# A change to a kernel

A Trainium2 kernel in raw Bass. Each change is traced through the code before it is run; then its result is given, and at the end why.

## The inputs

The reference program's inputs, by name, type and shape:

~~~text
x: float32 [16, 64, 256]
ctx_2048: float32 [16, 1601, 256]
itok_BxS_0_1023: int32 [16, 64]
L0_xattn_W_kvc: float32 [256, 64]
L0_xattn_W_dq: float32 [256, 96]
L0_xattn_W_uq: float32 [96, 2048]
L0_xattn_W_qr: float32 [96, 1024]
L0_xattn_W_uk: float32 [64, 2048]
L0_xattn_W_kr: float32 [64, 64]
L0_xattn_W_uv: float32 [64, 2048]
L0_xattn_W_o: float32 [2048, 256]
L0_attn_Wq: float32 [256, 256]
L0_attn_Wk: float32 [256, 256]
L0_attn_Wv: float32 [256, 256]
L0_attn_Wo: float32 [256, 256]
L0_ffn_w_router: float32 [8, 256]
L0_ffn_wg: float32 [8, 640, 256]
L0_ffn_wu: float32 [8, 640, 256]
L0_ffn_wd: float32 [8, 256, 640]
L0_ffn_sg: float32 [2, 640, 256]
L0_ffn_su: float32 [2, 640, 256]
L0_ffn_sd: float32 [2, 256, 640]
~~~

## The kernel

This version passes the check below. Parts that the changes do not touch are left out, as marked.

~~~python
from contextlib import ExitStack
import numpy as np
import concourse.bass as bass
from concourse import mybir
F32 = mybir.dt.float32
BF16 = mybir.dt.bfloat16
I32 = mybir.dt.int32
U32 = mybir.dt.uint32
ALU = mybir.AluOpType
ACT = mybir.ActivationFunctionType
AX = mybir.AxisListType
P = 128
B, LQ, D = 16, 64, 256
LK = 1601
T = B * LQ
NT = T // P
KT = D // P
TB = P // LQ
H, HD, KVC, QC, R = 16, 128, 64, 96, 64
NP_ = H // 2
LOOKBACK = 8
NEG = -1e30
XSCALE = float(1.0 / np.sqrt(np.float32(HD + R)))
EPS = 1e-5
DH = D // H
SSCALE = 1.0 / LQ ** 0.5
E, TOPK, I, NSH = 8, 2, 640, 2
IC = I // P
CA = 3 * P
WX = KT * 2 * I + IC * D
NU = (T * TOPK + E * (P - 1)) // P
# ... lines 32 to 38 stand in the diff
HEAD = {"reload": 32, "stats": 3, "power": 1, "norm": 1, "xT": 1, "xT_out": 1, "qc": 1, "qc_out": 1,
        "y": 1, "y_out": 1, "rotate": 2, "qT": 1, "qT_out": 1}
CHUNK = {"ctx": 64, "window": 4, "kv": 1, "kv_out": 1, "krotate": 2, "kT": 1, "kT_out": 1}
for _b in range(TB):
    CHUNK |= {f"scores{_b}": 1, f"max{_b}": 4, f"exp{_b}": 1, f"pT{_b}": 1, f"pT_out{_b}": 1,
              f"values{_b}": 1, f"sum{_b}": 2}
# ... lines 45 to 50 stand in the diff
def build(nc, dram):
    with ExitStack() as ctx:
        def sb(name, shape, dt=F32):
            return ctx.enter_context(nc.sbuf_tensor(name, shape, dt))
# ... lines 55 to 72 stand in the diff
            at = [0]
            def cut(*shape):
                n = int(np.prod(shape))
                part = store[:, at[0]:at[0] + n]
                at[0] += n
                letters = "abcd"[:len(shape)]
                return part.rearrange(f"p ({' '.join(letters)}) -> p {' '.join(letters)}",
                                      **dict(zip(letters[1:], shape[1:])))
            return cut
        cut = carve(w_shared[:].rearrange("p e n -> p (e n)"))
        w_uq, w_uk, w_uv, w_o = cut(H, QC), cut(H, KVC), cut(H, KVC), cut(H, D)
# ... lines 84 to 92 stand in the diff
        a_wv = cut_b(KT, D)
        a_wo = cut_b(2, D)
        x_sb = sb("x_sb", [P, NT, D])
        bn = sb("bn", [P, 6])
        mv1 = sb("mv1", [P, 2])
        eps = sb("eps", [P, 2])
        xr = sb("xr", [P, D])
        mv = sb("mv", [P, NT, 2])
        rstd = sb("rstd", [P, NT])
        xn = sb("xn", [P, D])
        xnT = sb("xnT", [P, KT, P])
        qcT = sb("qcT", [QC, P])
        ctxT = cut_b(TB, KT, P)
# ... lines 106 to 123 left out
        pr = cut_b(NP_, TB, LQ)
        srec = sb("srec", [P, NP_, TB])
        On = ctxT[:, 0].rearrange("p k t -> p (k t)").rearrange("p (b n c) -> p b n c", b=TB, n=NP_)
        OT = ctxT[:, 1].rearrange("p h (b q) -> p h b q", b=TB)
        seg_row_i = Pb[0:1, 0].rearrange("p n k -> p (n k)").bitcast(I32)
        seg_row = Pb[0:1, 1].rearrange("p n k -> p (n k)")
        far = sb("far", [1, 4])
        far_i = sb("far_i", [1, 1], I32)
        top_s = sb("top_s", [P, TB, NP_])
        new_s = sb("new_s", [P, TB, NP_])
        fade = sb("fade", [P, TB, NP_])
        g_mv = sb("g_mv", [P, 2])
        g_rstd = sb("g_rstd", [P, 1])
# ... lines 137 to 149 stand in the diff
        score = sb("score", [P, NT, E])
        rest = sb("rest", [P, NT, E])
        pref = sb("pref", [P, NT, E])
        pick = sb("pick", [P, TOPK, NT, E])
# ... lines 154 to 169 left out
        zeros = sil[:, 0:NU * D // ZC]
        dist = xT_all[:, :, 0, :]
        acc = xn3[:].rearrange("p n d -> p (n d)")[:, 0:TB * NP_ * (KVC + 1)].rearrange(
            "p (b n c) -> p b n c", b=TB, n=NP_)
        gdist = xT_all[:, 0, 0, :]
        prT = xn3[:].rearrange("p n d -> p (n d)")[:, 0:NP_ * P].rearrange("p (n t) -> p n t", n=NP_)
        hid = sb("hid", [P, I])
        kT = hid[:, 0:KT * P].rearrange("p (k t) -> p k t", k=KT)
# ... lines 178 to 180 left out
        names = """tiles_sent row_in far_ready g_step moe_in zero_set zeroed ws_in wr_in late_in c_xn3 c_xT_ps c_xT lg_ps lg e_done
            picked_done rank_ps slots_done scattered xs_in uxT_ps uxT ga_ps gb_ps sil_a sil_b hid_a hid_b
            hT_ps hT_a hT_b y_ps y_done y_out out_ready""".split()
        (tiles_sent, row_in, far_ready, g_step, moe_in, zero_set, zeroed, ws_in, wr_in, late_in, c_xn3, c_xT_ps, c_xT, lg_ps, lg, e_done,
         picked_done, rank_ps, slots_done, scattered, xs_in, uxT_ps, uxT, ga_ps, gb_ps, sil_a, sil_b, hid_a, hid_b,
         hT_ps, hT_a, hT_b, y_ps, y_done, y_out, out_ready) = [sem(n) for n in names]
        gathered = [sem(f"gathered{i}") for i in range(NT)]
        names = """const_in x_in wk_in wv_in wo_in aw_in ctx_in win_ready dve_step pool_step
            absorb_q_ps absorb_q absorb_k_ps absorb_k absorb_m_ps absorb_m
            mv_ready rstd_ready xn_ready xT_ps xT_done qc_ps qc_done kv_ps kv_raw ylat_ps qlat
            yrope_ps yrope_used qrope krope kT_ps kT_done qt_lo_ps qt_lo qt_hi_ps qt_hi kvx
            s_ps sub_done p_done pt_ps pt_done u_ps un_done ut_ps ut_done proj_ps x2_done ones_set
            bxn bT_ps bxT_done bq_ps bqm bkv_ps bk_done bv_done bs_ps bs_used bmax bsub bp_done bpt_ps
            bpt_done bo_ps bon bot_done bproj_ps x3_done out_done""".split()
        S = {n: sem(n) for n in names}
        (const_in, x_in, wk_in, wv_in, wo_in, aw_in, ctx_in, win_ready, dve_step, pool_step,
         absorb_q_ps, absorb_q, absorb_k_ps, absorb_k, absorb_m_ps, absorb_m,
         mv_ready, rstd_ready, xn_ready, xT_ps, xT_done, qc_ps, qc_done, kv_ps, kv_raw, ylat_ps, qlat,
         yrope_ps, yrope_used, qrope, krope, kT_ps, kT_done, qt_lo_ps, qt_lo, qt_hi_ps, qt_hi, kvx,
         s_ps, sub_done, p_done, pt_ps, pt_done, u_ps, un_done, ut_ps, ut_done, proj_ps, x2_done, ones_set,
         bxn, bT_ps, bxT_done, bq_ps, bqm, bkv_ps, bk_done, bv_done, bs_ps, bs_used, bmax, bsub, bp_done, bpt_ps,
         bpt_done, bo_ps, bon, bot_done, bproj_ps, x3_done, out_done) = [S[n] for n in names]
        block = ctx.enter_context(nc.Block())
        OC = TB * (2 * DH + 1)
        def bank(b, n=1, cols=512):
            return ps[:, b, 0:cols] if n == 1 else ps[:, b:b + n, 0:cols]
        class Stage:
            def __init__(self, eng, part, name, tile, chunk=0):
                base = {"HEAD": 0, "CHUNK": HEAD_STEPS, "TAIL": HEAD_STEPS + CHUNKS * CHUNK_STEPS}[part]
                self.table = {"HEAD": HEAD, "CHUNK": CHUNK, "TAIL": TAIL}[part]
                self.eng, self.steps = eng, self.table[name]
                self.base = tile * TILE_STEPS + chunk * CHUNK_STEPS + (base + before_stage(self.table, name))
                self.done = 0
                if not isinstance(self.base, int) or self.base > 0:
                    eng.wait_ge(g_step, self.base)
            def step(self, ins):
                self.done += 1
                ins.then_inc(g_step, 1)
                self.eng.wait_ge(g_step, self.base + self.done)
# ... lines 220 to 222 left out
        def chunks(eng, do):
            with eng.Fori(0, CHUNKS - 1) as c:
                do(c, False)
            do(CHUNKS - 1, True)
        def general(eng, tile):
            eng.wait_ge(far_ready, 1)
# ... lines 229 to 235 stand in the diff
        def after(eng, s, count):
            if not isinstance(count, int) or count > 0:
# ... lines 238 to 262 stand in the diff
            slots_flat = dram["x_slots"].rearrange("(p r) d -> p (r d)", p=P)
            n = NU * D // ZC
            for c in range(ZC):
                sp.dma_start(slots_flat[:, c * n:(c + 1) * n], zeros).then_inc(zeroed, 16)
            sp.wait_ge(absorb_m, 1)
            sp.dma_start(w_shared[:], dram["w_shared"]).then_inc(ws_in, 16)
            for e in range(E // 4):
                sp.dma_start(w_routed[:, e, :], dram["w_routed"][e]).then_inc(wr_in, 16)
            def g_tile(i):
                x = dram["x"].rearrange("(n p) d -> n p d", p=P)[i]
                sp.dma_start(xr[:], x).then_inc(g_step, 16)
                sp.dma_start(x_sb[:, i, :], x).then_inc(g_step, 16)
                def g_chunk(c, last):
                    Stage(sp, "CHUNK", "ctx", i, c)
                    rows = slice(LAST, LK) if last else bass.ds(c * P, P)
# ... lines 278 to 280 left out
                    sp.dma_start(gtab[:, 0, :], dram["rope_c_all"][rows, :]).then_inc(g_step, 16)
                    sp.dma_start(gtab[:, 1, :], dram["rope_s_all"][rows, :]).then_inc(g_step, 16)
                chunks(sp, g_chunk)
                sp.wait_ge(g_step, i * TILE_STEPS + TILE_STEPS)
                sp.sem_inc(tiles_sent, 1)
            general(sp, g_tile)
            sp.wait_ge(x2_done, NT)
            sp.wait_ge(win_ready, 1)
            for e in range(E // 2, E):
                sp.dma_start(w_routed[:, e, :], dram["w_routed"][e]).then_inc(late_in, 16)
            sp.wait_ge(x3_done, NT)
            for e in range(E // 4, E // 2):
                sp.dma_start(w_routed[:, e, :], dram["w_routed"][e]).then_inc(late_in, 16)
            def load_slots(u):
                after(sp, uxT_ps, u)
                sp.dma_start(xs[:], x_slots[u]).then_inc(xs_in, 16)
            def store_slots(u):
                sp.wait_ge(y_done, NA + u + 1)
                sp.dma_start(y_slots[u], y_sb[:]).then_inc(y_out, 16)
            x_slots = dram["x_slots"].rearrange("(u p) d -> u p d", p=P)
            y_slots = dram["y_slots"].rearrange("(u p) d -> u p d", p=P)
            sp.wait_ge(scattered, 16 * TOPK * NT)
# ... lines 303 to 309 left out
            for i in range(NT):
                sp.wait_ge(out_ready, i + 1)
                sp.dma_start(dram["out"].rearrange("(n p) d -> n p d", p=P)[i], x_sb[:, i, :]).then_inc(out_done, 16)
            sp.wait_ge(out_done, 16 * NT)
        @block.gpsimd
        def _(pool):
            steps = [0]
            def link(ins):
                steps[0] += 1
                ins.then_inc(pool_step, 1)
                pool.wait_ge(pool_step, steps[0])
            pool.memset(zeros, 0.0).then_inc(zero_set, 1)
            pool.memset(half[:], -0.5).then_inc(ones_set, 1)
            pool.memset(eps[:, 0:1], 0.0).then_inc(ones_set, 1)
            pool.memset(eps[:, 1:2], EPS).then_inc(ones_set, 1)
            pool.memset(kv_ext[:], 1.0).then_inc(ones_set, 1)
            pool.memset(v_ext, 0.0).then_inc(ones_set, 1)
            pool.wait_ge(ones_set, 5)
            for b in range(TB):
                pool.memset(v_ext[b * LQ:(b + 1) * LQ, :, :, b, 2 * DH:], 1.0).then_inc(ones_set, 1)
            pool.wait_ge(ones_set, 7)
# ... lines 331 to 340 stand in the diff
                    stage.end(pool.tensor_tensor(g_rstd[:], g_mv[:, 1:2], half[:, 0:1], ALU.pow))
            general(pool, g_tile)
            def b_subtract(i):
                pool.wait_ge(bmax, i + 1)
                s = sc.rearrange("p n b k -> p (n b) k")
                pool.tensor_tensor(s, s, smx[:].unsqueeze(2).to_broadcast([P, NP_ * TB, LQ]), ALU.subtract).then_inc(bsub, 1)
# ... lines 347 to 353 stand in the diff
            pool.wait_ge(zeroed, 16 * ZC)
            for k in range(TOPK):
                for i in range(NT):
                    pool.indirect_dma_start(dram["x_slots"], bass.IndirectOffsetOnAxis(ap=slot_i[:, k, i:i + 1], axis=0),
                                            xn3[:, i, :], None).then_inc(scattered, 16)
            pool.wait_ge(y_out, 16 * NU)
            pool.wait_ge(scattered, 16 * TOPK * NT)
            for i in range(NT):
                if i >= NA:
                    pool.wait_ge(uxT, NU + i + 1)
                for k in range(TOPK):
                    pool.indirect_dma_start(got[k][:, i, :], None, dram["y_slots"],
                                            bass.IndirectOffsetOnAxis(ap=slot_i[:, k, i:i + 1], axis=0)).then_inc(gathered[i], 16)
        @block.vector
        def _(dve):
            steps = [0, 0]
            def link(ins, base=0):
                steps[0] += 1
                ins.then_inc(dve_step, 1)
                dve.wait_ge(dve_step, base + steps[0])
            def join(i, link_, b, done):
                link_(dve.tensor_tensor(xr[:], x_sb[:, i, :], ps[:, b, 0:D], ALU.add))
                link_(dve.bn_stats(bn[:], xr[:]))
# ... lines 377 to 389 stand in the diff
            lo, hi = slice(0, hr), slice(hr, R)
            def normed(i, count, dst, used_sem, signal, used):
                dve.wait_ge(rstd_ready, count)
                after(dve, used_sem, used)
                dve.tensor_scalar(dst[:], x_sb[:, i, :], mv[:, i, 0:1], rstd[:, bass.ds(i, 1)],
                                  ALU.subtract, ALU.mult).then_inc(signal, 1)
            def rotate_k(tc, nc_, ts, ns):
                dve.tensor_tensor(Ktok[:, :, KVC:], kr_raw[:], tables(tc, nc_, TB), ALU.mult)
                dve.tensor_tensor(kr_t[:, :, lo], kr_raw[:, :, hi], tables(ts, ns, TB, lo), ALU.mult)
                return dve.tensor_tensor(kr_t[:, :, hi], kr_raw[:, :, lo], tables(ts, ns, TB, hi), ALU.mult)
            def rotate_q():
                y = ps[:, 2:4, :].rearrange("p b (h r) -> p (b h) r", r=R)
                dve.tensor_tensor(Qtok[:, :, KVC:], y, tables(rope_c, 0, H), ALU.mult)
# ... lines 403 to 408 left out
            def front_k(i, link_):
                dve.wait_ge(kv_raw, i + 1)
                after(dve, kT_ps, i)
                link_(rotate_k(rope_c, 1, rope_s, 1))
                dve.tensor_tensor(Ktok[:, :, KVC:], Ktok[:, :, KVC:], kr_t[:], ALU.add).then_inc(krope, 1)
            def front_q(i):
                dve.wait_ge(yrope_ps, i + 1)
                after(dve, qt_hi_ps, i)
                rotate_q().then_inc(yrope_used, 1)
                dve.wait_ge(yrope_used, i + 1)
                dve.tensor_tensor(Qtok[:, :, KVC:], Qtok[:, :, KVC:], qr_t, ALU.add).then_inc(qrope, 1)
            def front_qt(i):
                dve.wait_ge(qt_lo_ps, i + 1)
                dve.tensor_copy(QT[:, :, 0:8, :].rearrange("p b h q -> p h b q"),
                                ps[:, 0:2, :].rearrange("p n (h b q) -> p (n h) b q", b=TB, q=LQ)).then_inc(qt_lo, 1)
            def softmax_in(i, b, link_):
# ... lines 425 to 429 left out
                dve.tensor_tensor(Pb[:, b], s, nmx[:, b, :].unsqueeze(2).to_broadcast([P, NP_, P]),
# ... lines 431 to 437 left out
                                  ALU.mult).then_inc(un_done, 1)
            def residual(i, link_):
                dve.wait_ge(proj_ps, i + 1)
# ... lines 441 to 447 stand in the diff
                softmax_in(i, 1, link_)
                if ahead:
                    front_k(i + 1, link_)
                values_out(i, 0, link_)
                if ahead:
                    front_q(i + 1)
                values_out(i, 1, link_)
# ... lines 455 to 467 stand in the diff
            link(dve.tensor_reduce(far[:, 1:2], seg_row, AX.X, ALU.min))
# ... lines 469 to 477 stand in the diff
            with dve.Fori(1, NT - 1) as i:
                n = [0]
                def in_loop(ins):
                    n[0] += 1
                    ins.then_inc(dve_step, 1)
                    dve.wait_ge(dve_step, (i - 1) * K + (base + n[0]))
# ... lines 484 to 488 left out
            def g_tile(i):
                stage = Stage(dve, "HEAD", "stats", i)
# ... lines 491 to 501 left out
                def g_chunk(c, last):
# ... lines 503 to 514 left out
                    for b in range(TB):
# ... lines 516 to 527 left out
                        stage.end(dve.tensor_tensor(a, a, u, ALU.add))
# ... lines 529 to 531 left out
                stage.end(dve.tensor_tensor(Un, acc[:, :, :, 0:KVC], rec[:].unsqueeze(3).to_broadcast([P, TB, NP_, KVC]),
                                            ALU.mult))
                stage = Stage(dve, "TAIL", "join", i)
                stage.step(dve.tensor_tensor(xr[:], x_sb[:, i, :], ps[:, 7, 0:D], ALU.add))
                stage.step(dve.bn_stats(bn[:], xr[:]))
                dve.tensor_tensor(x_sb[:, i, :], x_sb[:, i, :], ps[:, 7, 0:D], ALU.add)
                stage.step(dve.bn_aggr(mv1[:], bn[:]))
                stage.end(dve.tensor_tensor(g_mv[:], mv1[:], eps[:], ALU.add))
                stage = Stage(dve, "TAIL", "keep", i)
# ... lines 541 to 546 stand in the diff
                for j in range(4):
                    last = dve.tensor_scalar(qm[:, :, :, j, :], q, hmask[:, j:j + 1], None, ALU.mult)
                last.then_inc(bqm, 1)
            def b_maximum(i):
                dve.wait_ge(bs_ps, i + 1)
                after(dve, bp_done, i)
                s = ps[:, 0:2, :].rearrange("p r (a k) -> p (r a) k", k=LQ)
                f = sc.rearrange("p n b k -> p (n b) k")
                dve.tensor_tensor(f, s, tril[:].unsqueeze(1).to_broadcast([P, NP_ * TB, LQ]), ALU.mult).then_inc(bs_used, 1)
                dve.wait_ge(bs_used, i + 1)
                dve.tensor_reduce(smx[:], f, AX.X, ALU.max).then_inc(bmax, 1)
            def values_of(rows):
                return ps[rows, 6:8, 0:NP_ // 2 * OC].rearrange("p g (n b c) -> p g n b c", n=NP_ // 2, b=TB)
            def b_divide(i, link_):
                dve.wait_ge(bo_ps, i + 1)
                link_(dve.reciprocal(srec[:].rearrange("p (g n) b -> p g n b", g=2), values_of(slice(0, P))[:, :, :, :, 2 * DH]))
                for h in range(2):
                    q = slice(LQ * h, LQ * h + LQ)
                    for b in range(TB):
                        o = values_of(q)[:, :, :, b, DH * h:DH * h + DH]
                        last = dve.tensor_tensor(On[q, b].rearrange("p (g n) c -> p g n c", g=2), o,
                                                 srec[q, :, b].rearrange("p (g n) -> p g n", g=2).unsqueeze(3).to_broadcast(
                                                     [LQ, 2, NP_ // 2, DH]), ALU.mult)
                last.then_inc(bon, 1)
            def b_residual(i, link_):
                dve.wait_ge(bproj_ps, i + 1)
# ... lines 573 to 579 stand in the diff
                    b_maximum(i + 1)
# ... lines 581 to 588 stand in the diff
            b_body(0, link, True, True, False)
            b_body(1, link, True, True, False)
            base = steps[0]
            K = 4
            with dve.Fori(2, NT - 2) as i:
                n = [0]
                def in_loop(ins):
                    n[0] += 1
                    ins.then_inc(dve_step, 1)
                    dve.wait_ge(dve_step, (i - 2) * K + (base + n[0]))
                b_body(i, in_loop, True, True, True)
                assert n[0] == K, n[0]
            steps[0] = base + K * (NT - 4)
            b_body(NT - 2, link, False, True, True)
            b_body(NT - 1, link, False, False, True)
            b_residual(NT - 2, link)
# ... lines 605 to 615 stand in the diff
            dve.tensor_scalar(logit[:].rearrange("p n e -> p (n e)"), ps[:, 4, 0:NT * E], -1.0, 87.0,
                              ALU.mult, ALU.min).then_inc(lg, 1)
            every = [P, NT, E]
            def over(t):
# ... lines 620 to 626 stand in the diff
            src = score
            for k in range(TOPK):
                link(dve.tensor_reduce(top[:, k, :], src[:], AX.X, ALU.max))
                link(dve.tensor_tensor(pref[:], src[:], over(top[:, k, :]), ALU.is_equal))
                link(dve.tensor_tensor(pref[:], pref[:], along(rank[:]), ALU.mult))
                link(dve.tensor_reduce(first[:], pref[:], AX.X, ALU.max))
                link(dve.tensor_tensor(pick[:, k], pref[:], over(first[:]), ALU.is_equal))
                if k == 0:
                    link(dve.scalar_tensor_tensor(rest[:], pick[:, 0], -2.0, score[:], ALU.mult, ALU.add))
                    src = rest
            link(dve.tensor_tensor(picked[:], pick[:, 0], pick[:, 1], ALU.add))
            dve.tensor_reduce(mine[:], picked[:].rearrange("p n e -> p e n"), AX.X, ALU.add).then_inc(picked_done, 1)
            link(dve.tensor_tensor(total[:], top[:, 0, :], top[:, 1, :], ALU.add))
# ... lines 640 to 670 left out
            def shared_out(i, routed):
                dve.wait_ge(y_ps, i + (routed + 1))
                dve.tensor_tensor(x_sb[:, i, :], x_sb[:, i, :], ps[:, 6, 0:D], ALU.add).then_inc(y_done, 1)
# ... lines 674 to 708 left out
            with dve.Fori(NA, NT - 2) as i:
                shared_tile(i, NU)
            for i in range(NA - 1):
                combine(i)
            shared_tile(NT - 2, NU)
            for i in range(NA - 1, NT - 2):
                combine(i)
            n = NT * NSH + NU - 2
# ... lines 717 to 719 left out
            unit_T(n + 1)
            shared_out(NT - 1, NU)
            dve.wait_ge(y_done, NT + NU)
# ... lines 723 to 732 stand in the diff
            act.copy(w_k[:, :, KVC:], ps[:, 0, 0:KT * R].rearrange("p (k r) -> p k r", r=R)).then_inc(absorb_k, 1)
            act.wait_ge(absorb_q_ps, 1)
            act.copy(w_q[:, 0].rearrange("p h c -> p (h c)"), ps[0:QC, 2:4, :].rearrange("p b n -> p (b n)")).then_inc(absorb_q, 1)
            def lat_at():
                return ps[:, 0:2, :].rearrange("p b (h c) -> p (b h) c", c=KVC)
            def qT_at(b):
                return ps[:, b:b + 2, :].rearrange("p n (h b q) -> p (n h) b q", b=TB, q=LQ)
            def kv_at():
                return ps[:, 2, 0:TB * (KVC + R)].rearrange("p (b c) -> p b c", b=TB)
            def kT_at():
                return ps[:, 2, 0:TB * P].rearrange("p (b t) -> p b t", t=P)
            def uT_at(b):
                return ps[:, 4 + 2 * b, :].rearrange("p (j h q) -> p j h q", j=NP_ // 2, h=2)
            def xT_out(i):
                act.wait_ge(xT_ps, i + 1)
                act.copy(xnT[:], ps[:, 0, 0:D].rearrange("p (k t) -> p k t", t=P)).then_inc(xT_done, 1)
            def qc_kv_out(i):
                act.wait_ge(qc_ps, i + 1)
                act.copy(qcT[:], ps[0:QC, 1, 0:P]).then_inc(qc_done, 1)
# ... lines 752 to 773 left out
            def pt_out(i, b):
                act.wait_ge(pt_ps, TB * i + b + 1)
                act.copy(PT[:, b], two(4 + 2 * b)).then_inc(pt_done, 1)
            def ut_out(i, b):
                act.wait_ge(ut_ps, TB * i + b + 1)
                act.copy(UT[:, :, :, b * LQ:(b + 1) * LQ], uT_at(b)).then_inc(ut_done, 1)
# ... lines 780 to 835 left out
            def b_xT_out(i):
                act.wait_ge(bT_ps, i + 1)
                act.copy(xnT[:], ps[:, 2, 0:D].rearrange("p (k t) -> p k t", t=P)).then_inc(bxT_done, 1)
            def b_OT_out(i):
                act.wait_ge(bT_ps, i + 4)
                act.copy(OT.rearrange("p h b q -> p b h q"),
                         ps[:, 2, D:2 * D].rearrange("p (b h q) -> p b h q", b=TB, h=2)).then_inc(bot_done, 1)
            def b_k_out(i):
                act.wait_ge(bkv_ps, i + 1)
                act.copy(kT, ps[:, 3, 0:KT * P].rearrange("p (k t) -> p k t", t=P)).then_inc(bk_done, 1)
            def b_v_out(i, parity):
                after(act, bo_ps, i - 1)
                for b in range(TB):
                    rows = slice(b * LQ, (b + 1) * LQ)
# ... lines 850 to 855 left out
            def b_step(i, parity, ahead, next_, behind):
# ... lines 857 to 861 left out
                act.copy(prT, two(4)).then_inc(bpt_done, 1)
# ... lines 863 to 942 left out
        def _(pe):
            def transpose(out, src):
                return pe.transpose(out, src, ident[:])
# ... lines 946 to 975 left out
            def scores_work(b, half_, window):
                at = ps[:, 4 + 2 * b + half_, :]
# ... lines 978 to 1003 left out
            def xT(i):
                pe.wait_ge(xn_ready, i + 1)
                after(pe, qt_lo, i)
                xT_work().then_inc(xT_ps, 1)
# ... lines 1008 to 1010 left out
            def kv(i):
                pe.wait_ge(ctx_in, (i + 1) * (16 * TB))
# ... lines 1013 to 1044 left out
            def values(i, b):
                pe.wait_ge(pt_done, TB * i + b + 1)
                pe.wait_ge(kvx, i + 1)
                values_work(b).then_inc(u_ps, 1)
# ... lines 1049 to 1054 left out
            def body(i, ahead, behind):
# ... lines 1056 to 1072 left out
                values(i, 1)
                if ahead:
                    k_T(i + 1)
                    q_T(i + 1, 0, qt_lo_ps)
                values_T(i, 1)
                if ahead:
# ... lines 1079 to 1086 stand in the diff
            for h in range(H):
                last = pe.matmul(ps[0:QC, 2 + h // 8, (h % 8) * KVC:(h % 8 + 1) * KVC], w_uq[:, h, :], w_uk[:, h, :],
                                 start=True, stop=True)
# ... lines 1090 to 1092 left out
            qc(0)
            pe.wait_ge(absorb_q, 1)
            kv(0)
# ... lines 1096 to 1102 stand in the diff
                    for p in range(2):
                        head = 4 * j + 2 * p + h
                        last = pe.matmul(ps[KVC * p:KVC * (p + 1), 4 + n // 2, (n % 2) * D:(n % 2 + 1) * D],
                                         w_uv[:, head, :], w_o[:, head, :], start=True, stop=True)
# ... lines 1107 to 1111 left out
            pe.wait_ge(win_ready, 1)
# ... lines 1113 to 1146 left out
            def b_transposes(x, o):
# ... lines 1148 to 1151 left out
                if x is not None:
                    pe.wait_ge(bxn, x + 1)
# ... lines 1154 to 1156 left out
                last.then_inc(bT_ps, 1)
            def b_qkv(i):
# ... lines 1159 to 1166 left out
                tall(a_wq, 2).then_inc(bq_ps, 1)
# ... lines 1168 to 1173 left out
            def b_scores(i):
# ... lines 1175 to 1177 left out
                for r in range(2):
                    rows = slice(64 * r, 64 * r + 64)
# ... lines 1180 to 1203 left out
            def b_project(i):
                pe.wait_ge(bot_done, i + 1)
                for h in range(2):
                    last = pe.matmul(ps[:, 5, 0:D], OT[:, h], a_wo[:, h, :], start=h == 0, stop=h == 1)
                last.then_inc(bproj_ps, 1)
            def b_step(i, parity, ahead, next_, behind):
# ... lines 1210 to 1212 left out
                b_probs_T(i)
                if ahead:
                    b_qkv(i + 2)
# ... lines 1216 to 1222 stand in the diff
            b_scores(0)
            b_qkv(1)
            b_step(0, 0, True, True, False)
# ... lines 1226 to 1235 left out
            for g in range(NT // 2):
                pe.wait_ge(c_xn3, 2 * g + 2)
                for i in (2 * g, 2 * g + 1):
                    for k in range(KT):
# ... lines 1240 to 1246 stand in the diff
                    for k in range(KT):
                        last = pe.matmul(ps[:, 4, i * E:(i + 1) * E], xT_all[:, i, k, :], w_router[:, k, :],
                                         start=k == 0, stop=k == KT - 1)
            last.then_inc(lg_ps, 1)
            def ranks():
                pe.wait_ge(picked_done, 1)
                flat = picked[:].rearrange("p n e -> p (n e)")
                pe.matmul(ps[:, 7, 0:NT * E], before[:], flat, start=True, stop=False)
                for ago in range(1, NT):
                    pe.matmul(ps[:, 7, ago * E:NT * E], ones[:], flat[:, 0:(NT - ago) * E], start=False, stop=ago == NT - 1)
                pe.matmul(ps[:, 7, NT * E:(NT + 1) * E], ones[:], mine[:], start=True, stop=True).then_inc(rank_ps, 1)
            def gate_up(w, signal, lo, hi, banks):
# ... lines 1259 to 1351 left out
            pe.wait_ge(uxT, NA + NU + 1)
# ... lines 1353 to 1355 left out
            pe.wait_ge(y_done, NA + NU - 1)
# ... lines 1357 to 1363 left out
def rope_tables():
    half = R // 2
    inv = (np.float32(1.0) / np.float32(10000.0) ** (np.arange(half, dtype=np.float32) / np.float32(half))).astype(np.float32)
    ang = np.arange(LK, dtype=np.float32)[:, None] * inv
    c, s = np.cos(ang), np.sin(ang)
    return np.concatenate([c, c], 1).astype(np.float32), np.concatenate([-s, s], 1).astype(np.float32)
def constants():
    cos, sin = rope_tables()
    part = np.arange(P)
    pos = part % LQ
    two = lambda t: np.stack([t[pos], t[:P]], 1)
    sel = np.zeros((P, TB, P), np.float32)
    for b in range(TB):
# ... lines 1377 to 1391 stand in the diff
    }
def laid_out(inputs):
    a = {k: np.asarray(v) for k, v in inputs.items()}
    g = lambda n: a["L0_xattn_" + n]
    s = lambda n: a["L0_attn_" + n]
    rows = lambda w: w.reshape(KT, P, -1).transpose(1, 0, 2)
    heads = lambda w, n: w.reshape(n, H, HD).transpose(2, 1, 0)
    def expert(gate, up, down):
        n = gate.shape[0]
# ... lines 1401 to 1427 stand in the diff
    for name in ("x_slots", "y_slots"):
        dram[name] = nc.dram_tensor(name, (NU * P, D), F32, kind="Internal").ap()
    dram["out"] = nc.dram_tensor("out_0_dram", (T, D), F32, kind="ExternalOutput").ap()
    build(nc, dram)
    r = run_bass_kernel_spmd(nc, [arrays], core_ids=[0])
    return r.results[0]["out_0_dram"].reshape(B, LQ, D)
~~~

## The check

Each version is built for the chip and then run in the instruction-level simulator with its race detector on. The run must end, and the outputs must be finite and agree with the reference within bounds. A version can fail by a data race, a semaphore race, a deadlock, NaN or inf, wrong values, a read of memory that it has not written, or a refusal by the build. The simulator fills memory that was never written with NaN and refuses most reads of bytes that still belong to an earlier tile. The race detector takes semaphore waits and drains, with what follows from them, as order. Queue order serves between TensorE's matmuls and transposes, except in the row-tile case below; on another engine it does not order a compute instruction's write after an earlier compute instruction's read, whatever the distance. It also counts as data races, when nothing orders them, two engines on one PSUM bank and 32-partition quadrant, reads included; two matmuls from different row tiles of one tiling mode into one bank and quadrant; and two Pool instructions in which different Q7 cores both read or both write the same 16 partitions, the cores being counted from each operand's start partition. A wait on an engine's compute instruction covers its earlier compute instructions. Most reads of SBUF or PSUM bytes last written under another tensor's name are refused, padding included.

## Change 1, to the kernel above

~~~diff
--- before.py
+++ after.py
@@ -32,7 +32,7 @@
 ZC = 16
 NA = NT // 2
 UA = NA * NSH
-WARM_UP = 26
+WARM_UP = 12
 CHUNKS = -(-LK // P)
 LAST = LK - P
 SEEN = (CHUNKS - 1) * P - LAST
@@ -45,6 +45,9 @@
 TAIL = {"divide": 2, "uT": 1, "uT_out": 1, "project": 1, "join": 4, "power2": 1, "keep": 1}
 HEAD_STEPS, CHUNK_STEPS, TAIL_STEPS = (sum(x.values()) for x in (HEAD, CHUNK, TAIL))
 TILE_STEPS = HEAD_STEPS + CHUNKS * CHUNK_STEPS + TAIL_STEPS
+PACK_A = {"ident": P, "rope_c": 2 * R, "rope_s": 2 * R, "sel": TB * P // 2, "keypos": P, "seg": NT}
+PACK_B = {"tril": LQ, "hmask": 4, "w_router": KT * E, "ones": P, "before": P, "rank": E, "upto": E * E, "steps_of": E,
+          "unit_no": NU}
 def before_stage(part, name):
     keys = list(part)
     return sum(part[k] for k in keys[:keys.index(name)])
@@ -55,18 +58,22 @@
         def sem(name):
             return ctx.enter_context(nc.semaphore(name))
         ps = ctx.enter_context(nc.psum_tensor("ps", [P, 8, 512], F32))
-        ident = sb("ident", [P, P])
-        rope_c = sb("rope_c", [P, 2, R])
-        rope_s = sb("rope_s", [P, 2, R])
-        sel = sb("sel", [P, TB, P], BF16)
-        tril = sb("tril", [P, LQ])
-        hmask = sb("hmask", [P, 4])
-        keypos = sb("keypos", [P, P])
+        consts_a = sb("consts_a", [P, sum(PACK_A.values())])
+        consts_b = sb("consts_b", [P, sum(PACK_B.values())])
+        def packed(store, table, name):
+            at = before_stage(table, name)
+            return store[:, at:at + table[name]]
+        ident = packed(consts_a, PACK_A, "ident")
+        rope_c = packed(consts_a, PACK_A, "rope_c").rearrange("p (n r) -> p n r", n=2)
+        rope_s = packed(consts_a, PACK_A, "rope_s").rearrange("p (n r) -> p n r", n=2)
+        sel = packed(consts_a, PACK_A, "sel").bitcast(BF16).rearrange("p (b t) -> p b t", b=TB)
+        keypos = packed(consts_a, PACK_A, "keypos")
+        seg_i = packed(consts_a, PACK_A, "seg").bitcast(I32)
+        tril = packed(consts_b, PACK_B, "tril")
+        hmask = packed(consts_b, PACK_B, "hmask")
         half = sb("half", [P, NT])
-        seg_i = sb("seg_i", [P, NT], I32)
         seg = sb("seg", [P, NT])
         win = sb("win", [P, NT, P], BF16)
-        w_dq = sb("w_dq", [P, KT, QC])
         w_shared = sb("w_shared", [P, NSH, WX])
         w_routed = sb("w_routed", [P, E, WX])
         def carve(store):
@@ -84,9 +91,10 @@
         cut = carve(w_routed[:, E // 2:, :].rearrange("p e n -> p (e n)"))
         w_q = cut(2, H, KVC)[0:QC]
         cut_b = carve(w_routed[:, E // 4:E // 2, :].rearrange("p e n -> p (e n)"))
-        w_kvcT = sb("w_kvcT", [KVC, D])
-        w_kr = sb("w_kr", [KVC, R])
-        w_k = sb("w_k", [P, KT, KVC + R])
+        w_kT = sb("w_kT", [KVC, D + R])
+        w_kvcT, w_kr = w_kT[:, 0:D], w_kT[:, D:]
+        w_kd = sb("w_kd", [P, KT, KVC + R + QC])
+        w_k, w_dq = w_kd[:, :, 0:KVC + R], w_kd[:, :, KVC + R:]
         w_m = cut(NP_, D)
         a_wq = cut_b(KT, D)
         a_wk = cut_b(KT, D)
@@ -137,13 +145,13 @@
         segc = sb("segc", [P, 1])
         gwin = sb("gwin", [P, P], BF16)
         gtab = sb("gtab", [P, 2, R])
-        w_router = sb("w_router", [P, KT, E])
-        ones = sb("ones", [P, P])
-        before = sb("before", [P, P])
-        rank = sb("rank", [P, E])
-        upto = sb("upto", [P, E, E])
-        steps_of = sb("steps_of", [P, E])
-        unit_no = sb("unit_no", [P, NU])
+        w_router = packed(consts_b, PACK_B, "w_router").rearrange("p (k e) -> p k e", k=KT)
+        ones = packed(consts_b, PACK_B, "ones")
+        before = packed(consts_b, PACK_B, "before")
+        rank = packed(consts_b, PACK_B, "rank")
+        upto = packed(consts_b, PACK_B, "upto").rearrange("p (e f) -> p e f", e=E)
+        steps_of = packed(consts_b, PACK_B, "steps_of")
+        unit_no = packed(consts_b, PACK_B, "unit_no")
         xn3 = sb("xn3", [P, NT, D])
         xT_all = sb("xT_all", [P, NT, KT, P])
         logit = sb("logit", [P, NT, E])
@@ -229,7 +237,7 @@
             flag = eng.value_load(far_i[0:1, 0:1], min_val=0, max_val=2)
             with eng.If(flag > 0):
                 eng.wait_ge(x2_done, NT)
-                eng.wait_ge(rstd_ready, NT + 1)
+                eng.wait_ge(rstd_ready, NT + 2)
                 with eng.Fori(0, NT) as i:
                     tile(i)
                 eng.wait_ge(g_step, NT * TILE_STEPS)
@@ -238,25 +246,20 @@
                 eng.wait_ge(s, count)
         @block.sync
         def _(sp):
-            for dst, src in ((w_uq[:], dram["w_uq"]), (w_uk[:], dram["w_uk"]),
-                             (w_kvcT[:], dram["w_kvcT"]), (w_kr[:], dram["w_kr"]),
-                             (w_k[:, :, 0:KVC], dram["w_kvc"]), (w_dq[:], dram["w_dq"]),
-                             (w_q[:, 1], dram["w_qr"])):
-                sp.dma_start(dst, src).then_inc(wk_in, 16)
+            sp.dma_start(w_shared[:].rearrange("p e n -> p (e n)")[:, 0:H * (QC + KVC)], dram["w_uqk"]).then_inc(wk_in, 16)
+            sp.dma_start(w_kT[:], dram["w_kT"]).then_inc(wk_in, 16)
+            sp.dma_start(w_kd[:], dram["w_kd"]).then_inc(wk_in, 16)
+            sp.dma_start(w_q[:, 1], dram["w_qr"]).then_inc(wk_in, 16)
             def load_ctx(i):
                 after(sp, kv_ps, i)
                 for b in range(TB):
                     sp.dma_start(ctxT[:, b], dram["ctxT"][TB * i + b].rearrange(
                         "(k p) n -> p k n", p=P)[:, :, 0:P]).then_inc(ctx_in, 16)
             load_ctx(0)
-            sp.dma_start(w_uv[:], dram["w_uv"]).then_inc(wv_in, 16)
-            sp.dma_start(w_o[:], dram["w_o"]).then_inc(wo_in, 16)
-            sp.dma_start(seg_row_i, dram["seg_row"]).then_inc(row_in, 16)
-            for dst, src in ((w_router, "w_router"), (ones, "ones"), (before, "before"), (rank, "rank"),
-                             (upto, "upto"), (steps_of, "steps_of"), (unit_no, "unit_no")):
-                sp.dma_start(dst[:], dram[src]).then_inc(moe_in, 16)
-            for dst, src in ((a_wq, "a_wq"), (a_wk, "a_wk"), (a_wv, "a_wv"), (a_wo, "a_wo")):
-                sp.dma_start(dst[:], dram[src]).then_inc(aw_in, 16)
+            sp.dma_start(w_shared[:].rearrange("p e n -> p (e n)")[:, H * (QC + KVC):H * (QC + 2 * KVC + D)], dram["w_uvo"]
+                         ).then_inc(wv_in, 16)
+            sp.dma_start(consts_b[:], dram["consts_b"]).then_inc(moe_in, 16)
+            sp.dma_start(w_routed[:, E // 4, 0:4 * KT * D], dram["a_w"]).then_inc(aw_in, 16)
             with sp.Fori(1, NT) as i:
                 load_ctx(i)
             sp.wait_ge(zero_set, 1)
@@ -331,10 +334,11 @@
             def rstd_of(i, count):
                 pool.wait_ge(mv_ready, count)
                 pool.tensor_tensor(rstd[:, bass.ds(i, 1)], mv[:, i, 1:2], half[:, 0:1], ALU.pow).then_inc(rstd_ready, 1)
-            pool.wait_ge(mv_ready, 1)
-            pool.tensor_tensor(rstd[:], mv[:, :, 1], half[:], ALU.pow).then_inc(rstd_ready, 1)
+            rstd_of(0, 1)
+            pool.wait_ge(mv_ready, 2)
+            pool.tensor_tensor(rstd[:, 1:], mv[:, 1:, 1], half[:, 1:], ALU.pow).then_inc(rstd_ready, 1)
             with pool.Fori(0, NT) as i:
-                rstd_of(i, i + 2)
+                rstd_of(i, i + 3)
             def g_tile(i):
                 for part, name in (("HEAD", "power"), ("TAIL", "power2")):
                     stage = Stage(pool, part, name, i)
@@ -347,7 +351,7 @@
             with pool.Fori(0, NT) as i:
                 b_subtract(i)
             for lo, hi in ((0, NT - 2), (NT - 2, NT)):
-                pool.wait_ge(mv_ready, NT + 1 + hi)
+                pool.wait_ge(mv_ready, NT + 2 + hi)
                 pool.tensor_tensor(rstd[:, lo:hi], mv[:, lo:hi, 1], half[:, lo:hi], ALU.pow).then_inc(rstd_ready, 1)
             pool.wait_ge(slots_done, 1)
             pool.wait_ge(c_xn3, NT)
@@ -377,13 +381,13 @@
                 dve.tensor_tensor(x_sb[:, i, :], x_sb[:, i, :], ps[:, b, 0:D], ALU.add).then_inc(done, 1)
                 link_(dve.bn_aggr(mv1[:], bn[:]))
                 dve.tensor_tensor(mv[:, i, :], mv1[:], eps[:], ALU.add).then_inc(mv_ready, 1)
+            def stats(i):
+                link(dve.bn_stats(bn[:], x_sb[:, i, :]))
+                link(dve.bn_aggr(mv1[:], bn[:]))
+                return dve.tensor_tensor(mv[:, i, :], mv1[:], eps[:], ALU.add)
             dve.wait_ge(x_in, 16)
             dve.wait_ge(ones_set, 7)
-            for i in range(NT):
-                link(dve.bn_stats(bn[:], x_sb[:, i, :]))
-                link(dve.bn_aggr(mv1[:], bn[:]))
-                last = dve.tensor_tensor(mv[:, i, :], mv1[:], eps[:], ALU.add)
-            last.then_inc(mv_ready, 1)
+            stats(0).then_inc(mv_ready, 1)
             def tables(t, which, n, part=slice(0, R)):
                 return t[:, which, part].unsqueeze(1).to_broadcast([P, n, part.stop - part.start])
             hr = R // 2
@@ -441,7 +445,7 @@
                 join(i, link_, 7, x2_done)
             def body(i, link_, ahead, behind):
                 if ahead:
-                    normed(i + 1, 1, xn, xT_ps, xn_ready, i + 1)
+                    normed(i + 1, 2, xn, xT_ps, xn_ready, i + 1)
                 softmax_in(i, 0, link_)
                 if behind:
                     residual(i - 1, link_)
@@ -455,13 +459,20 @@
                 if ahead:
                     front_qt(i + 1)
             normed(0, 1, xn, xT_ps, xn_ready, 0)
-            dve.wait_ge(const_in, 16 * 8)
+            dve.wait_ge(const_in, 16)
             link(dve.tensor_copy(seg[:], seg_i[:]))
             link(dve.tensor_scalar(seg[:], seg[:], -LOOKBACK / 2, None, ALU.add))
             link(dve.tensor_tensor(dist, keypos[:].unsqueeze(1).to_broadcast([P, NT, P]),
                                    seg[:].unsqueeze(2).to_broadcast([P, NT, P]), ALU.subtract))
             link(dve.tensor_tensor(dist, dist, dist, ALU.mult))
             dve.tensor_scalar(win[:], dist, (LOOKBACK / 2) ** 2, NEG, ALU.is_gt, ALU.mult).then_inc(win_ready, 1)
+            dve.wait_ge(x_in, 16 * 2)
+            for i in range(1, NT):
+                last = stats(i)
+            last.then_inc(mv_ready, 1)
+            front_k(0, link)
+            front_q(0)
+            front_qt(0)
             dve.wait_ge(row_in, 16)
             link(dve.tensor_copy(seg_row, seg_row_i))
             link(dve.tensor_reduce(far[:, 0:1], seg_row, AX.X, ALU.max))
@@ -469,9 +480,6 @@
             link(dve.tensor_scalar(far[:, 2:3], far[:, 0:1], float(P - 1), None, ALU.is_gt))
             link(dve.tensor_scalar(far[:, 3:4], far[:, 1:2], 0.0, None, ALU.is_lt))
             dve.tensor_tensor(far_i[:], far[:, 2:3], far[:, 3:4], ALU.add).then_inc(far_ready, 1)
-            front_k(0, link)
-            front_q(0)
-            front_qt(0)
             body(0, link, True, False)
             base = steps[0]
             K = 8
@@ -541,6 +549,7 @@
                 dve.tensor_scalar(mv[:, i, :], g_mv[:], 0.0, None, ALU.add)
                 stage.end(dve.tensor_scalar(rstd[:, bass.ds(i, 1)], g_rstd[:], 0.0, None, ALU.add))
             general(dve, g_tile)
+            dve.wait_ge(moe_in, 16)
             def b_queries(i):
                 dve.wait_ge(bq_ps, i + 1)
                 q = ps[:, 2, 0:KT * P].rearrange("p (k b q) -> p k b q", k=KT, b=TB)
@@ -573,7 +582,7 @@
                 join(i, link_, 5, x3_done)
             def b_body(i, link_, ahead, next_, behind):
                 if ahead:
-                    normed(i + 2, NT + 1, xn, bT_ps, bxn, i + 2)
+                    normed(i + 2, NT + 2, xn, bT_ps, bxn, i + 2)
                 if behind:
                     b_residual(i - 2, link_)
                 if next_:
@@ -581,8 +590,8 @@
                 if ahead:
                     b_queries(i + 2)
                 b_divide(i, link_)
-            normed(0, NT + 1, xn, bT_ps, bxn, 0)
-            normed(1, NT + 1, xn, bT_ps, bxn, 1)
+            normed(0, NT + 2, xn, bT_ps, bxn, 0)
+            normed(1, NT + 2, xn, bT_ps, bxn, 1)
             b_queries(0)
             b_maximum(0)
             b_queries(1)
@@ -605,11 +614,11 @@
             def c_norm(i):
                 dve.tensor_scalar(xn3[:, i, :], x_sb[:, i, :], mv[:, i, 0:1], rstd[:, i:i + 1],
                                   ALU.subtract, ALU.mult).then_inc(c_xn3, 1)
-            dve.wait_ge(rstd_ready, NT + 2)
+            dve.wait_ge(rstd_ready, NT + 3)
             for i in range(NT - 2):
                 c_norm(i)
             b_residual(NT - 1, link)
-            dve.wait_ge(rstd_ready, NT + 3)
+            dve.wait_ge(rstd_ready, NT + 4)
             for i in range(NT - 2, NT):
                 c_norm(i)
             dve.wait_ge(lg_ps, 1)
@@ -620,7 +629,7 @@
                 return t.unsqueeze(2).to_broadcast(every)
             def along(t):
                 return t.unsqueeze(1).to_broadcast(every)
-            dve.wait_ge(moe_in, 16 * 7)
+            dve.wait_ge(moe_in, 16)
             dve.wait_ge(e_done, 1)
             link(dve.tensor_scalar(score[:], score[:], 1.0, None, ALU.add))
             link(dve.reciprocal(score[:], score[:]))
@@ -723,10 +732,11 @@
             combine(NT - 1)
         @block.scalar
         def _(act):
-            act.dma_start(x_sb[:], dram["x"].rearrange("(n p) d -> p n d", p=P)).then_inc(x_in, 16)
-            for dst, src in ((ident, "ident"), (rope_c, "rope_c"), (rope_s, "rope_s"), (sel, "sel"), (seg_i, "seg"),
-                             (keypos, "keypos"), (tril, "tril"), (hmask, "hmask")):
-                act.dma_start(dst[:], dram[src]).then_inc(const_in, 16)
+            x_tiles = dram["x"].rearrange("(n p) d -> p n d", p=P)
+            act.dma_start(x_sb[:, 0:1, :], x_tiles[:, 0:1, :]).then_inc(x_in, 16)
+            act.dma_start(consts_a[:], dram["consts_a"]).then_inc(const_in, 16)
+            act.dma_start(x_sb[:, 1:, :], x_tiles[:, 1:, :]).then_inc(x_in, 16)
+            act.dma_start(seg_row_i, dram["seg_row"]).then_inc(row_in, 16)
             def two(b):
                 return ps[:, b:b + 2, :].rearrange("p b (h t) -> p (b h) t", t=P)
             act.wait_ge(absorb_k_ps, 1)
@@ -1079,8 +1089,8 @@
                     q_T(i + 1, 1, qt_hi_ps)
             pe.wait_ge(zero_set, 1)
             keep_warm(WARM_UP)
-            pe.wait_ge(wk_in, 16 * 7)
-            pe.wait_ge(const_in, 16 * 8)
+            pe.wait_ge(wk_in, 16 * 4)
+            pe.wait_ge(const_in, 16)
             for k in range(KT):
                 last = pe.matmul(ps[:, 0, k * R:(k + 1) * R], w_kvcT[:, k * P:(k + 1) * P], w_kr[:], start=True, stop=True)
             last.then_inc(absorb_k_ps, 1)
@@ -1096,7 +1106,6 @@
             y_lat(0)
             y_rope(0)
             pe.wait_ge(wv_in, 16)
-            pe.wait_ge(wo_in, 16)
             for j in range(NP_ // 2):
                 for h in range(2):
                     n = 2 * j + h
@@ -1216,7 +1225,7 @@
                 b_values(i, parity)
                 if behind:
                     b_project(i - 1)
-            pe.wait_ge(aw_in, 16 * 4)
+            pe.wait_ge(aw_in, 16)
             b_transposes(0, None)
             b_qkv(0)
             b_transposes(1, None)
@@ -1240,7 +1249,7 @@
                         c = ((i % 2) * KT + k) * P
                         last = transpose(ps[:, g, c:c + P], xn3[:, i, k * P:(k + 1) * P])
                 last.then_inc(c_xT_ps, 1)
-            pe.wait_ge(moe_in, 16 * 7)
+            pe.wait_ge(moe_in, 16)
             for g in range(NT // 2):
                 pe.wait_ge(c_xT, g + 1)
                 for i in (2 * g, 2 * g + 1):
@@ -1377,15 +1386,15 @@
         sel[:, b, :] = (part[:, None] // LQ == b) & (part[:, None] % LQ == part[None, :] % LQ)
     return {
         "ident": np.eye(P, dtype=np.float32),
-        "rope_c": two(cos), "rope_s": two(sin),
+        "rope_c": two(cos).reshape(P, 2 * R), "rope_s": two(sin).reshape(P, 2 * R),
         "rope_c_all": cos, "rope_s_all": sin,
-        "sel": sel.astype(mybir.dt.np(BF16)),
+        "sel": np.ascontiguousarray(sel.astype(mybir.dt.np(BF16)).reshape(P, TB * P)).view(np.float32),
         "keypos": np.broadcast_to(np.arange(P, dtype=np.float32), (P, P)),
         "tril": (np.arange(LQ)[None, :] <= pos[:, None]).astype(np.float32),
         "ones": np.ones((P, P), np.float32),
         "before": (part[:, None] < part[None, :]).astype(np.float32),
         "rank": np.broadcast_to(E - np.arange(E, dtype=np.float32), (P, E)),
-        "upto": np.broadcast_to(np.tril(np.ones((E, E), np.float32)), (P, E, E)),
+        "upto": np.broadcast_to(np.tril(np.ones((E, E), np.float32)).reshape(E * E), (P, E * E)),
         "steps_of": np.broadcast_to(P * np.arange(E, dtype=np.float32), (P, E)),
         "unit_no": np.broadcast_to(np.arange(NU, dtype=np.float32), (P, NU)),
         "hmask": np.stack([(part // DH) % 4 == j for j in range(4)], 1).astype(np.float32),
@@ -1401,27 +1410,33 @@
         gu = np.stack([gate, up], 1).transpose(0, 3, 1, 2).reshape(n, KT, P, 2 * I).transpose(0, 2, 1, 3)
         dn = down.transpose(0, 2, 1).reshape(n, IC, P, D).transpose(0, 2, 1, 3)
         return np.concatenate([gu.reshape(n, P, -1), dn.reshape(n, P, -1)], 2)
+    flat = lambda w: np.ascontiguousarray(w).reshape(w.shape[0], -1)
+    c = constants()
+    c["seg"] = np.ascontiguousarray(a["itok_BxS_0_1023"].reshape(NT, P).T.astype(np.int32)).view(np.float32)
+    c["w_router"] = flat(rows(a["L0_ffn_w_router"].T))
+    pack = lambda table: np.concatenate([c[n] for n in table], 1)
+    a_wo = s("Wo").reshape(NP_, 2, DH, D).transpose(0, 2, 1, 3).reshape(P, 2, D)
     return {
         "x": a["x"].reshape(T, D),
         "ctxT": a["ctx_2048"].transpose(0, 2, 1),
-        "seg": a["itok_BxS_0_1023"].reshape(NT, P).T,
         "seg_row": a["itok_BxS_0_1023"].reshape(1, T),
-        "w_uq": heads(g("W_uq"), QC), "w_uk": heads(g("W_uk"), KVC), "w_uv": heads(g("W_uv"), KVC),
-        "w_kvcT": g("W_kvc").T, "w_kr": g("W_kr"), "w_kvc": rows(g("W_kvc")),
-        "w_dq": rows(g("W_dq")), "w_qr": g("W_qr").reshape(QC, H, R),
-        "w_o": g("W_o").reshape(H, HD, D).transpose(1, 0, 2),
-        "a_wq": rows(s("Wq")), "a_wk": rows(s("Wk")), "a_wv": rows(s("Wv")),
-        "w_router": rows(a["L0_ffn_w_router"].T),
+        "consts_a": pack(PACK_A), "consts_b": pack(PACK_B),
+        "rope_c_all": c["rope_c_all"], "rope_s_all": c["rope_s_all"],
+        "w_uqk": np.concatenate([flat(heads(g("W_uq"), QC)), flat(heads(g("W_uk"), KVC))], 1),
+        "w_uvo": np.concatenate([flat(heads(g("W_uv"), KVC)), flat(g("W_o").reshape(H, HD, D).transpose(1, 0, 2))], 1),
+        "w_kT": np.concatenate([g("W_kvc").T, g("W_kr")], 1),
+        "w_kd": np.concatenate([rows(g("W_kvc")), np.zeros((P, KT, R), np.float32), rows(g("W_dq"))], 2),
+        "w_qr": g("W_qr").reshape(QC, H, R),
+        "a_w": np.concatenate([flat(rows(s("Wq"))), flat(rows(s("Wk"))), flat(rows(s("Wv"))), flat(a_wo)], 1),
         "w_routed": expert(*(a["L0_ffn_" + n] for n in ("wg", "wu", "wd"))),
         "w_shared": expert(*(a["L0_ffn_" + n] for n in ("sg", "su", "sd"))).transpose(1, 0, 2),
-        "a_wo": s("Wo").reshape(NP_, 2, DH, D).transpose(0, 2, 1, 3).reshape(P, 2, D),
     }
 def kernel(**inputs):
     import concourse.bacc as bacc
     from concourse.bass_utils import run_bass_kernel_spmd
     nc = bacc.Bacc("TRN2", target_bir_lowering=False, num_devices=1)
     arrays, dram = {}, {}
-    for name, a in {**laid_out(inputs), **constants()}.items():
+    for name, a in laid_out(inputs).items():
         a = np.ascontiguousarray(a)
         arrays["in_" + name] = a
         dram[name] = nc.dram_tensor("in_" + name, a.shape, mybir.dt.from_np(a.dtype), kind="ExternalInput").ap()
~~~

### Trace

1. The diff, in order.
- WARM_UP goes from 26 to 12. PACK_A and PACK_B tables are added.
- Constants move into consts_a and consts_b as views. w_kT and w_kd replace five weight tensors.
- `general` waits for rstd_ready NT + 2.
- SP loads are merged: wk_in has 4 DMAs, and wv_in, moe_in and aw_in have one each. wo_in goes unused, and seg_row leaves SP.
- Pool splits the first rstd batch in two, and its later mv_ready counts rise by one.
- DVE adds `stats(i)`. It computes tile 0 first and tiles 1 to 7 after the window; the far test follows front_qt(0). rstd_ready counts rise by one, and a moe_in wait precedes b_queries.
- ACT loads x_sb in two DMAs on x_in, with consts_a between them, then seg_row.
- PE wait counts follow. The host packs the arrays.

2. Do the merged weight DMAs land where the views read? `w_uq, w_uk, w_uv, w_o = cut(...)` take 16·96 = 1536, 1024, 1024 and 4096 elements. w_uqk fills 0:2560 and w_uvo fills 2560:7680. WX = 2·2·640 + 5·256 = 3840, so two shared slots hold exactly 7680. The four a_w parts take 512 each, 2048 in all, from the start of w_routed[:, 2], the order in which cut_b hands them out. The widths agree.

3. Do the packed constants keep their bytes? sel has 256 bf16 values, or 128 fp32 words, which is `TB * P // 2`. seg is 8 int32 words viewed as fp32, moved by a plain copy of equal dtype and bitcast back. w_router is 16 wide, upto 64, rope 128. The host packs with `for n in table`, in the order that `before_stage` sums. All views read consts_a or consts_b, the names that the DMAs write.

4. w_kd has a zero gap of R columns per k, which ACT later overwrites in `w_k[:, :, KVC:]`. Is that write ordered after the DMA? ACT waits for absorb_k_ps, incremented by a PE matmul issued after `pe.wait_ge(wk_in, 16 * 4)`. Four DMAs increment wk_in, and the wait takes the total of 64, so the write follows the load.

5. mv_ready and rstd_ready by hand. mv_ready: stats(0) gives 1, the batch of tiles 1 to 7 gives 2, then x2 joins give 3 to 10 (NT = 8). Pool: `rstd_of(0, 1)` gives rstd_ready 1, the batch gives 2, and `rstd_of(i, i + 3)` waits 3 to 10 and gives 3 to 10, so NT + 2 = 10. The later waits are NT + 2 + 6 = 16 and 18 for mv_ready, giving rstd_ready 11 and 12. DVE waits for 10, 11 and 12. The counts match.

6. bn and mv1 reuse: could bn_aggr of tile 2 overwrite mv1 while tile 1's last tensor_tensor reads it? Tile 2's linked bn_stats comes between, and its wait covers earlier DVE instructions. For tile 0 to tile 1, `normed(0, 1, ...)` waits for rstd_ready 1, which Pool raises only after mv_ready 1. No race is left.

7. Does moving the far test make a cycle? far_ready now follows front_qt(0), which needs PE work on wk_in, const_in, ctx_in and xn_ready. SP issues its weight and first context loads before its own `general`, and the remaining load_ctx trips wait only on kv_ps. Pool's first rstd work precedes its general too. No printed line needs far_ready for the front of tile 0. seg_row_i in Pb is loaded once, and DVE uses it before body(0) writes Pb.

8. tril and hmask now come with consts_b. `dve.wait_ge(moe_in, 16)` stands before b_queries and b_maximum, and a single DMA increments moe_in. PE's use of w_router has its own wait for 16. const_in likewise has one DMA and waits of 16.

9. x_in. ACT issues:
`act.dma_start(x_sb[:, 0:1, :], ...).then_inc(x_in, 16)`, then consts_a on const_in, then
`act.dma_start(x_sb[:, 1:, :], ...).then_inc(x_in, 16)`.
No wait stands on ACT between the first and the third. DVE has `dve.wait_ge(x_in, 16)` before stats(0), and later `dve.wait_ge(x_in, 16 * 2)`. Can the first wait be met by anything but the first DMA? The Trainium skill's page "DMA: Bandwidth & Descriptors" states that completion is not FIFO per issuing engine, that each participating SDMA engine posts its own +1, and that two DMAs in flight on one semaphore let a wait pass before the earlier one has fully landed. Both transfers span 128 partitions and so use 16 engines each. With tile 0 complete on 15 engines and one engine of the second transfer finished, x_in is 16 while part of tile 0 is missing.

10. Could another wait separate them? DVE's wait is after both issues in principle, and nothing DVE does holds back ACT's third DMA. const_in between them is only incremented; ACT waits for absorb_k_ps only after all four DMAs. So the wait for 16 can be met by increments of either transfer. The second wait, for 32, takes the total and is sound.

11. Do other semaphores have the same shape? ctx_in: load_ctx(i) waits for kv_ps i, so the next pair is issued only after the previous wait was met. wk_in waits for its full total. row_in, moe_in, aw_in and wv_in have one DMA. The gathers use one semaphore per tile. x_in is the only new partial wait.

12. Weighing. The layouts, counts and waits of steps 2 to 8 hold on the printed lines. Step 9 leaves a wait of 16 that two unordered increments can meet, on every build. It is both a semaphore race and a possible stale read of x_sb tile 0; the semaphore fault concerns the very wait that would order the data. The forecast is a report of a semaphore race on x_in.

Verdict before the run: it fails with a semaphore race (chance of passing: 8 in 100).

### Result

The version failed with a semaphore race.

~~~text
SemaphoreRace: DVE (I-464) waits for semaphore $145 x_in >= 16, which can be met by Activation (I-1481) (incremented it to 16) and also by Activation (I-1483) (incremented it to 32): on hardware the wait may pass after either.
~~~

## Trying a fix

Step 9 found it: $145 is x_in, I-464 is DVE's wait for 16 before stats(0), and I-1481 and I-1483 are ACT's tile 0 and tiles 1 to 7 loads. Each load needs its own semaphore; the unused wo_in gives its place, so the split and issue order stay.

~~~diff
--- before.py
+++ after.py
@@ -194,5 +194,5 @@
          hT_ps, hT_a, hT_b, y_ps, y_done, y_out, out_ready) = [sem(n) for n in names]
         gathered = [sem(f"gathered{i}") for i in range(NT)]
-        names = """const_in x_in wk_in wv_in wo_in aw_in ctx_in win_ready dve_step pool_step
+        names = """const_in x_in wk_in wv_in x_rest_in aw_in ctx_in win_ready dve_step pool_step
             absorb_q_ps absorb_q absorb_k_ps absorb_k absorb_m_ps absorb_m
             mv_ready rstd_ready xn_ready xT_ps xT_done qc_ps qc_done kv_ps kv_raw ylat_ps qlat
@@ -202,5 +202,5 @@
             bpt_done bo_ps bon bot_done bproj_ps x3_done out_done""".split()
         S = {n: sem(n) for n in names}
-        (const_in, x_in, wk_in, wv_in, wo_in, aw_in, ctx_in, win_ready, dve_step, pool_step,
+        (const_in, x_in, wk_in, wv_in, x_rest_in, aw_in, ctx_in, win_ready, dve_step, pool_step,
          absorb_q_ps, absorb_q, absorb_k_ps, absorb_k, absorb_m_ps, absorb_m,
          mv_ready, rstd_ready, xn_ready, xT_ps, xT_done, qc_ps, qc_done, kv_ps, kv_raw, ylat_ps, qlat,
@@ -467,5 +467,5 @@
             link(dve.tensor_tensor(dist, dist, dist, ALU.mult))
             dve.tensor_scalar(win[:], dist, (LOOKBACK / 2) ** 2, NEG, ALU.is_gt, ALU.mult).then_inc(win_ready, 1)
-            dve.wait_ge(x_in, 16 * 2)
+            dve.wait_ge(x_rest_in, 16)
             for i in range(1, NT):
                 last = stats(i)
@@ -736,5 +736,5 @@
             act.dma_start(x_sb[:, 0:1, :], x_tiles[:, 0:1, :]).then_inc(x_in, 16)
             act.dma_start(consts_a[:], dram["consts_a"]).then_inc(const_in, 16)
-            act.dma_start(x_sb[:, 1:, :], x_tiles[:, 1:, :]).then_inc(x_in, 16)
+            act.dma_start(x_sb[:, 1:, :], x_tiles[:, 1:, :]).then_inc(x_rest_in, 16)
             act.dma_start(seg_row_i, dram["seg_row"]).then_inc(row_in, 16)
             def two(b):
~~~

One DMA now increments x_in and one increments x_rest_in, so each wait for 16 takes the whole of its own load. The semaphore count does not change, because wo_in had no user left on a printed line. The remaining risk is a fault that the report hid, in the split statistics, the packed views or the left-out lines; the counts of step 5 hold, so a pass is likely. Chance of passing: 86 in 100.

The patched version passed the check.

The run confirms that the report on x_in is gone and that the check finds no other fault behind it. The patch cures the fault and adds no order beyond a full wait for each load; it keeps the split, the issue order and the semaphore count, and gives up nothing. No run tested one hunk of the change alone, and the patched version was not run on a chip.

## Why change 1 failed

The rule comes from the message and from the Trainium skill's DMA page: each engine of a DMA adds its own 1, so with two DMAs in flight on one semaphore a wait for less than their total can pass before the earlier has landed. That page reports stale reads of this kind on trn2.

Before the change one DMA raised x_in, so the wait for 16 took its total.

The trace in hindsight. Step 9 decided it, and both runs agree with it.

Two steps contain false words. Step 1: "replace five weight tensors"; w_kvcT, w_kr, w_k and w_dq are four. Step 10: "DVE's wait is after both issues in principle"; no printed line orders DVE's wait after the second ACT issue, though the conclusion does not need it.

Steps 7 and 11 rest partly on left-out lines, among them those of `kv` after its wait on ctx_in. The patched version keeps the moved far test, the ctx_in scheme and the packed seg of step 3, and its pass shows no deadlock, race or wrong value from them in the simulator.

To carry over. When one load is split into several DMAs on the same semaphore, check every wait on it: a wait that does not count a DMA's increments is sound only where those increments are ordered after the wait, or after the increments that it counts. Otherwise it does not show that the counted loads have landed.
